# A change to a kernel

A Trainium2 kernel in Tile. Each change is traced through the code before it is run; then its result is given, and at the end why.

## The inputs

From the reference program:

~~~python
kernel_name = 'mk_conv_preact_d2_conv_nchw32_5b27bc'
~~~

The reference program's inputs, by name, type and shape:

~~~text
x: float32 [8, 32, 128, 128]
L0_conv_dct_w: float32 [256, 8, 1, 1]
L0_conv_w1: float32 [256, 256, 1, 1]
L0_conv_w2: float32 [256, 1, 3, 3]
L0_conv_w3: float32 [256, 256, 1, 1]
L0_conv_w4: float32 [256, 1, 3, 3]
L0_conv_w5: float32 [256, 256, 1, 1]
L0_conv_w6: float32 [256, 1, 3, 3]
L0_conv_inv_dct_w: float32 [256, 8, 1, 1]
L0_conv_agg_w: float32 [32, 256, 1, 1]
L1_conv_kernel: float32 [5, 5]
~~~

## The kernel

This version passes the check below.

~~~python
from collections import deque
from contextlib import ExitStack
import concourse.bass as bass
import concourse.tile as tile
from concourse import mybir
from concourse._compat import with_exitstack
F32 = mybir.dt.float32
BF16 = mybir.dt.bfloat16
U32 = mybir.dt.uint32
AF = mybir.ActivationFunctionType
ALU = mybir.AluOpType
ORDERED = {mybir.EngineType.PE, mybir.EngineType.DVE, mybir.EngineType.Activation}
P = 128
C, K, H, W = 32, 8, 128, 128
CK = C * K
NO = 25
R = 8
NS = H // R
TW = 12
NT = 11
QW = TW + 4
HR = 38
HX = W + 4
EPS = 1e-5
TAPS = (
    (-1, 0, 1, -1),
    (None, -1, 0, 1),
    (0, 1, -1, 0),
    (1, None, None, None),
)
C_ID = 2
C_B = 132
C_G = C_B + 152
C_G2 = C_G + 128
C_M32 = C_G2 + 32
C_M16 = C_M32 + 32
C_Q = C_M16 + 16
C_BASE = C_Q + 1
C_N = C_BASE + 4
@with_exitstack
def bm3d_conv_preact(
    ctx: ExitStack,
    tc: tile.TileContext,
    x: bass.AP,
    dct_w: bass.AP,
    w1: bass.AP,
    w2: bass.AP,
    w3: bass.AP,
    w4: bass.AP,
    w5: bass.AP,
    w6: bass.AP,
    inv_w: bass.AP,
    agg_w: bass.AP,
    k5: bass.AP,
    consts: bass.AP,
    out: bass.AP,
):
    nc = tc.nc
    NB = x.shape[0]
    const = ctx.enter_context(tc.tile_pool(name="const", bufs=1))
    cst = const.tile([P, C_N], F32, name="cst")
    nc.sync.dma_start(cst, consts)
    ident = cst[:, C_ID : C_ID + P]
    lw1 = const.tile([P, 2, CK], F32, name="lw1")
    lw3 = const.tile([P, 2, CK], F32, name="lw3")
    lw5 = const.tile([P, 2, CK], F32, name="lw5")
    ldct = const.tile([P, 2, P], F32, name="ldct")
    lagg = const.tile([P, 2, C], F32, name="lagg")
    dwd = const.tile([P, 3, 3, 4, 3, C], F32, name="dwd")
    tb = [const.tile([P, 4, 3, W], F32, name=f"t{i}") for i in range(3)]
    tv = [const.tile([P, R + 2, W + 2], F32, name=f"tv{i}") for i in range(3)]
    for t in tv:
        nc.gpsimd.memset(t, 0.0)
    dwv = const.tile([P, 3, 9], F32, name="dwv")
    for n, w in enumerate((w2, w4, w6)):
        nc.sync.dma_start(dwv[:, n], w[P:CK].rearrange("p o a b -> p (o a b)"))
    band = const.tile([P, 5, P], F32, name="band")
    ones = const.tile([C, P], F32, name="ones")
    nc.gpsimd.memset(ones, 1.0)
    neg = const.tile([P, 60], F32, name="neg")
    nc.vector.memset(neg, 0.0)
    nc.vector.tensor_copy(neg[:, 28:32], cst[:, C_B + 24 : C_B + 24 + P : 32])
    inner = const.tile([P, 2], F32, name="inner")
    for i in range(2):
        nc.vector.tensor_reduce(
            inner[:, i : i + 1],
            cst[:, C_M32 + 3 * i : C_M32 + C : 4],
            axis=mybir.AxisListType.X,
            op=ALU.add,
        )
    nc.vector.tensor_scalar(inner, inner, -1.0, 1.0, op0=ALU.mult, op1=ALU.add)
    with tc.tile_pool(name="setup", bufs=1) as sp, tc.tile_pool(
        name="setup_ps", bufs=2, space=bass.MemoryType.PSUM
    ) as spp:
        dwt = sp.tile([P, 3, 4, 9], F32, name="dwt")
        for n, w in enumerate((w2, w4, w6)):
            for g in range(4):
                nc.sync.dma_start(
                    dwt[C * g : C * (g + 1), n],
                    w[:P].rearrange("(q c) o a b -> c q (o a b)", c=C),
                )
            nc.vector.memset(dwd[0:C, n, 1], 0.0)
            for u in range(4):
                for g in range(4):
                    s = slice(C * g, C * (g + 1))
                    dy = TAPS[u][g]
                    if dy is None:
                        continue
                    to = dwd[s, n, u] if u < 3 else tb[n][s, :, 0, : 3 * C].rearrange(
                        "p q (d c) -> p q d c", c=C
                    )
                    nc.vector.tensor_tensor(
                        to,
                        cst[s, C_M32 : C_M32 + C]
                        .unsqueeze(1)
                        .unsqueeze(1)
                        .to_broadcast([C, 4, 3, C]),
                        dwt[s, n, :, 3 * dy + 3 : 3 * dy + 6]
                        .unsqueeze(3)
                        .to_broadcast([C, 4, 3, C]),
                        ALU.mult,
                    )
        wide = {}
        for name, w in (("w1", w1), ("w3", w3), ("w5", w5)):
            t = sp.tile([P, 2, CK], F32, name=f"nat_{name}", tag=f"nat_{name}")
            nc.sync.dma_start(t, w.rearrange("(m p) i a b -> p m (i a b)", p=P))
            if name == "w1":
                nat, t = t, sp.tile([P, 2, CK], F32, name="w1_kc")
                for m in range(2):
                    nc.vector.tensor_copy(
                        t[:, m].rearrange("p (k c) -> p k c", c=C),
                        nat[:, m].rearrange("p (c k) -> p k c", k=K),
                    )
            wide[name] = t
        for name, dst in (("w1", lw1), ("w3", lw3), ("w5", lw5)):
            for g in range(2):
                ps = spp.tile([P, CK], F32, name=f"ps_{name}_{g}", tag="ps")
                for m in range(2):
                    src = wide[name][:, m, g * P : (g + 1) * P]
                    nc.tensor.transpose(ps[:, m * P : (m + 1) * P], src, ident)
                nc.scalar.copy(dst[:, g], ps)
        dq = sp.tile([P, 2, K], F32, name="dq")
        for k in range(K):
            for m in range(2):
                nc.sync.dma_start(
                    dq[16 * k : 16 * (k + 1), m],
                    dct_w.rearrange("(m c i) k a b -> k m c (i a b)", m=2, i=K)[k, m],
                )
        m16 = sp.tile([P, 16], F32, name="m16")
        nc.vector.tensor_add(
            m16, cst[:, C_M32 : C_M32 + 16], cst[:, C_M32 + 16 : C_M32 + C]
        )
        for m in range(2):
            nc.vector.tensor_tensor(
                ldct[:, m].rearrange("p (c i) -> p c i", i=K),
                m16.unsqueeze(2).to_broadcast([P, 16, K]),
                dq[:, m].unsqueeze(1).to_broadcast([P, 16, K]),
                ALU.mult,
            )
        iv = sp.tile([P, 2, K], F32, name="iv")
        nc.sync.dma_start(iv, inv_w.rearrange("(m p) k a b -> p m (k a b)", p=P))
        ag = sp.tile([C, CK], F32, name="ag")
        nc.sync.dma_start(ag, agg_w.rearrange("c i a b -> c (i a b)"))
        for m in range(2):
            ib = sp.tile([P, P], F32, name=f"ib_{m}", tag="ib")
            nc.vector.tensor_tensor(
                ib.rearrange("p (c k) -> p c k", k=K),
                cst[:, C_M16 : C_M16 + 16].unsqueeze(2).to_broadcast([P, 16, K]),
                iv[:, m].unsqueeze(1).to_broadcast([P, 16, K]),
                ALU.mult,
            )
            ps = spp.tile([P, C], F32, name=f"ps_ag_{m}", tag="ps")
            nc.tensor.transpose(ps, ag[:, m * P : (m + 1) * P], ident[:C, :C])
            agt = sp.tile([P, C], F32, name=f"agt_{m}", tag="agt")
            nc.scalar.copy(agt, ps)
            ps2 = spp.tile([P, C], F32, name=f"ps_ia_{m}", tag="ps")
            nc.tensor.matmul(ps2, ib, agt, start=True, stop=True)
            nc.scalar.copy(lagg[:, m], ps2)
        kb = sp.tile([P, 25], F32, name="kb")
        nc.sync.dma_start(kb, k5.rearrange("a b -> (a b)").partition_broadcast(P))
        for dx in range(5):
            nc.vector.tensor_scalar(
                band[:, dx], cst[:, 0:P], kb[:, dx : dx + 1], None, op0=ALU.mult
            )
            for i in range(1, 5):
                nc.vector.scalar_tensor_tensor(
                    band[:, dx],
                    cst[:, i : i + P],
                    kb[:, 5 * i + dx : 5 * i + dx + 1],
                    band[:, dx],
                    op0=ALU.mult,
                    op1=ALU.add,
                )
    keep = ctx.enter_context(tc.tile_pool(name="keep", bufs=1))
    xnp = ctx.enter_context(tc.tile_pool(name="xn", bufs=1))
    xbp = ctx.enter_context(tc.tile_pool(name="xb", bufs=2))
    accp = ctx.enter_context(tc.tile_pool(name="acc", bufs=1))
    work = ctx.enter_context(tc.tile_pool(name="work", bufs=2))
    dram = ctx.enter_context(
        tc.tile_pool(name="dram", bufs=2, space=bass.MemoryType.DRAM)
    )
    ps_dw = ctx.enter_context(
        tc.tile_pool(name="ps_dw", bufs=1, space=bass.MemoryType.PSUM)
    )
    ps_x = ctx.enter_context(
        tc.tile_pool(name="ps_x", bufs=5, space=bass.MemoryType.PSUM)
    )
    ps_d = ctx.enter_context(
        tc.tile_pool(name="ps_d", bufs=1, space=bass.MemoryType.PSUM)
    )
    dsum = keep.tile([P, R + 2, W + 2], F32, name="dsum")
    nc.gpsimd.memset(dsum, 0.0)
    xtd, xbd, idxd, x1d, stats = {}, {}, {}, {}, {}
    queues = {"D": deque(), "A": deque(), "P": deque()}
    def push(task):
        want = next(task, None)
        if want:
            queues[want[0]].append((want[1], task))
    def run(which, credit=1e9):
        q, took = queues[which], 0.0
        for _ in range(len(q) if which != "D" else 1000):
            if not q or took >= credit:
                break
            cost, task = q.popleft()
            took += cost
            push(task)
        return took
    def inverse_std(dst, var, tmp):
        nc.vector.tensor_scalar(tmp, var, EPS, None, op0=ALU.add)
        yield "A", 0
        nc.scalar.activation(tmp, tmp, AF.Sqrt)
        yield "D", 0.1
        nc.vector.reciprocal(dst, tmp)
    def group_stats(mv, name):
        lhsT = cst[:, C_G : C_G + P]
        mr = work.tile([P, 2], F32, name=f"mr_{name}", tag="mr")
        tmp = work.tile([P, 2], F32, name=f"tmp_{name}", tag="stmp")
        yield "P", 0
        pm = ps_x.tile([P, 512], F32, name=f"pm_{name}", tag="x")
        nc.tensor.matmul(pm[:, 0:1], lhsT, mv[:, 0:1], start=True, stop=True)
        nc.scalar.copy(mr[:, 0:1], pm[:, 0:1])
        yield "D", 0.3
        nc.vector.tensor_sub(tmp[:, 0:1], mv[:, 0:1], mr[:, 0:1])
        nc.vector.scalar_tensor_tensor(
            tmp[:, 1:2], tmp[:, 0:1], tmp[:, 0:1], mv[:, 1:2], op0=ALU.mult, op1=ALU.add
        )
        yield "P", 0
        pv = ps_x.tile([P, 512], F32, name=f"pv_{name}", tag="x")
        nc.tensor.matmul(pv[:, 0:1], lhsT, tmp[:, 1:2], start=True, stop=True)
        nc.scalar.copy(tmp[:, 0:1], pv[:, 0:1])
        yield "D", 0.2
        yield from inverse_std(mr[:, 1:2], tmp[:, 0:1], tmp[:, 0:1])
        return mr
    def prep(b):
        xn = xnp.tile([P, HR, HX], F32, name=f"xn_{b}", tag="xn")
        for rg in range(4):
            s = slice(C * rg, C * (rg + 1))
            lo = 32 * rg - 3
            a, z = max(lo, 0), min(lo + HR, H)
            nc.sync.dma_start(xn[s, a - lo : z - lo, 2 : 2 + W], x[b, :, a:z, :])
            for r in range(HR):
                y = lo + r
                if y < 0 or y >= H:
                    y = min(max(y, 0), H - 1)
                    nc.sync.dma_start(
                        xn[s, r : r + 1, 2 : 2 + W], x[b, :, y : y + 1, :]
                    )
        yield "P", 0
        yield "D", 5.5
        st = work.tile([P, 8, 6], F32, name=f"st_{b}", tag="st")
        for i in range(8):
            nc.vector.bn_stats(
                st[:, i], xn[:, 3 + 4 * i : 7 + 4 * i, 2 : 2 + W]
            )
        mv = work.tile([P, 2], F32, name=f"mv_{b}", tag="mv")
        nc.vector.bn_aggr(mv, st.rearrange("p a b -> p (a b)"))
        yield "A", 0
        nc.scalar.copy(xn[:, :, 0:2], xn[:, :, 2:3].to_broadcast([P, HR, 2]))
        nc.scalar.copy(
            xn[:, :, 2 + W :], xn[:, :, 1 + W : 2 + W].to_broadcast([P, HR, 2])
        )
        mr = yield from group_stats(mv, f"a{b}")
        nc.vector.tensor_scalar(
            xn, xn, mr[:, 0:1], mr[:, 1:2], op0=ALU.subtract, op1=ALU.mult
        )
        push(sources(b, xn))
        idx = work.tile([P, 4, 8, K, 4], U32, name=f"idx_{b}", tag="idx", bufs=1)
        left = [32]
        for i in range(5):
            nr = 8 if i < 4 else 2
            wc = W // 2 if i < 4 else W
            halves = [W // wc]
            for x0 in range(0, W, wc):
                pd = ps_d.tile([P, 512], F32, name=f"pd_{b}_{i}_{x0}", tag="pd")
                seen = set()
                for o2 in range(13, NO, 2):
                    yield "D", 1.7
                    push(
                        squares(b, i, pd, seen, xn, o2, 8 * i + 2, nr, x0, wc, halves, idx, left)
                    )
    def sources(b, xn):
        xl = dram.tile([H, W, C], F32, name=f"xl_{b}", tag="xl")
        for r in range(0, 32, 4):
            yield "P", 0
            pt = ps_x.tile([P, 4, P], F32, name=f"px_{b}_{r}", tag="x")
            for q in range(4):
                nc.tensor.transpose(pt[:, q], xn[:, 3 + r + q, 2 : 2 + W], ident)
            xs = work.tile([P, 4, P], F32, name=f"xs_{b}_{r}", tag="xs")
            nc.scalar.copy(xs, pt)
            for q in range(4):
                nc.gpsimd.dma_start(
                    xl.rearrange("(g r) x c -> r x g c", g=4)[r + q],
                    xs[:, q].rearrange("p (g c) -> p g c", c=C),
                )
        xt = xtd[b] = dram.tile([H, QW, NT, C], F32, name=f"xtd_{b}", tag="xtd")
        for j in range(QW):
            ta, tz = (1 if j < 2 else 0), (NT if j < 10 else NT - 1)
            xa = TW * ta + j - 2
            nc.gpsimd.dma_start(
                xt[:, j, ta:tz], xl[:, xa : xa + TW * (tz - ta - 1) + 1 : TW]
            )
        for ja, jz, t, at in ((0, 2, 0, 0), (10, QW, NT - 1, W - 1)):
            nc.gpsimd.dma_start(
                xt[:, ja:jz, t], xl[:, at : at + 1].to_broadcast([H, jz - ja, C])
            )
    def squares(b, i, pd, seen, xn, o2, a, nr, x0, wc, halves, idx, left):
        ds = []
        for e in range(2):
            o = o2 + e
            dy, dx = o // 5 - 2, o % 5 - 2
            cs, n = x0 - max(dx, 0) + 2, wc + abs(dx)
            df = work.tile([P, R + 2, 66], F32, name=f"df_{b}_{i}_{x0}_{o}", tag="df", bufs=4)
            if n * (nr + dy) > (R + 2) * 66:
                raise ValueError("df")
            d = df.rearrange("p r c -> p (r c)")[:, : (nr + dy) * n].rearrange(
                "p (r c) -> p r c", c=n
            )
            nc.vector.tensor_sub(
                d,
                xn[:, a - dy : a + nr, cs : cs + n],
                xn[:, a : a + nr + dy, cs + dx : cs + dx + n],
            )
            k = (o2 - 13) // 2
            ds.append((2 if e == 0 else 0, k + e, dy, max(dx, 0), d))
            ds.append((1 if e else 3, 5 - k, 0, max(-dx, 0), d))
        yield "A", 0
        nc.scalar.activation(ds[0][4], ds[0][4], AF.Square)
        nc.scalar.activation(ds[2][4], ds[2][4], AF.Square)
        yield "P", 0
        for j, at, r0, c0, d in ds:
            nc.tensor.matmul(
                pd[C * j : C * (j + 1), : nr * wc],
                neg[:, 28 - 4 * at : 60 - 4 * at],
                d[:, r0 : r0 + nr, c0 : c0 + wc],
                start=j not in seen,
                stop=o2 == 23,
                skip_group_check=True,
            )
            seen.add(j)
        if o2 < 23:
            return
        if i and x0 == 0:
            nc.scalar.copy(dsum[:, 0:2, 1 : 1 + W], dsum[:, 8:10, 1 : 1 + W])
        if i == 0:
            cuts = [(0, 1, inner[:, 0:1]), (1, nr, 1.0)]
        elif i == 4:
            cuts = [(0, 1, 1.0), (1, 2, inner[:, 1:2])]
        else:
            cuts = [(0, nr, 1.0)]
        for u, v, scale in cuts:
            nc.scalar.activation(
                dsum[:, 2 + u : 2 + v, 1 + x0 : 1 + x0 + wc],
                pd[:, u * wc : v * wc].rearrange("p (r w) -> p r w", w=wc),
                AF.Copy,
                scale=scale,
            )
        halves[0] -= 1
        if halves[0]:
            return
        yield "D", 4.6
        j0 = 2 if i == 0 else 0
        nj = (2 if i == 4 else 8) - j0
        v = work.tile([P, R, W + 2], F32, name=f"v_{b}_{i}", tag="v", bufs=1)
        cost = work.tile([P, R, W], F32, name=f"cost_{b}_{i}", tag="cost", bufs=1)
        nc.vector.tensor_add(
            v[:, :nj], dsum[:, j0 : j0 + nj], dsum[:, j0 + 1 : j0 + 1 + nj]
        )
        nc.vector.tensor_add(v[:, :nj], v[:, :nj], dsum[:, j0 + 2 : j0 + 2 + nj])
        nc.vector.tensor_add(cost[:, :nj], v[:, :nj, 0:W], v[:, :nj, 1 : 1 + W])
        nc.vector.tensor_add(cost[:, :nj], cost[:, :nj], v[:, :nj, 2 : 2 + W])
        for h in range(0, nj, 4):
            yield "P", 0
            hr = min(4, nj - h)
            pt = ps_x.tile([P, 4, P], F32, name=f"pt_{b}_{i}_{h}", tag="x")
            for q in range(hr):
                nc.tensor.transpose(pt[:, q], cost[:, h + q], ident)
            ct = work.tile([P, 4, P], F32, name=f"ct_{b}_{i}_{h}", tag="ct")
            for j, (o, n) in enumerate(((12, 7), (0, 6), (13, 6), (1, 6))):
                nc.scalar.copy(
                    ct[:, :hr, 4 * o : 4 * o + 8 * n - 4]
                    if n == 1
                    else ct[:, :hr].rearrange("p h (z r) -> p h z r", r=4)[:, :, o : o + 2 * n - 1 : 2],
                    pt[:, :hr, C * j : C * j + 4 * n].rearrange("p h (a r) -> p h a r", r=4),
                )
            mx = work.tile([P, 16, K], F32, name=f"mx_{b}_{i}_{h}", tag="mx")
            for q in range(hr):
                yield "D", 1.85
                y = 8 * i - 2 + j0 + h + q
                for rg in range(4):
                    c25 = ct[:, q, rg : rg + 4 * NO - 3 : 4]
                    nc.vector.max(mx[:, 4 * q + rg], c25)
                    nc.vector.max_index(
                        idx[:, rg, y // 4, :, y % 4], mx[:, 4 * q + rg], c25
                    )
                left[0] -= 1
                if not left[0]:
                    push(places(b, idx))
    def places(b, idx):
        dst = idxd[b] = dram.tile([32, K * 4, W], BF16, name=f"idxd_{b}", tag="idxd")
        for rg in range(4):
            yield "D", 2.6
            o = work.tile([P, 256], F32, name=f"o_{b}_{rg}", tag="lin_o", bufs=1)
            ct = work.tile([P, 256], F32, name=f"cn_{b}_{rg}", tag="lin_c", bufs=1)
            nc.vector.tensor_copy(o, idx[:, rg].rearrange("p s k y -> p (s k y)"))
            nc.vector.tensor_scalar(ct, o, 5.0, None, op0=ALU.is_ge)
            for lim in (10.0, 15.0, 20.0):
                nc.vector.scalar_tensor_tensor(
                    ct, o, lim, ct, op0=ALU.is_ge, op1=ALU.add
                )
            nc.vector.scalar_tensor_tensor(
                o, ct, float(QW - 5), o, op0=ALU.mult, op1=ALU.add
            )
            o3 = o.rearrange("p (s y) -> p s y", y=4)
            nc.vector.tensor_tensor(
                o3,
                o3,
                cst[:, C_BASE : C_BASE + 4].unsqueeze(1).to_broadcast([P, 64, 4]),
                ALU.add,
            )
            yield "P", 0
            for h in range(2):
                pt = ps_x.tile([P, 512], F32, name=f"pi_{b}_{rg}_{h}", tag="x")
                nc.tensor.transpose(pt[:, :P], o[:, h * P : (h + 1) * P], ident)
                li = work.tile([P, P], BF16, name=f"li_{b}_{rg}_{h}", tag="li")
                nc.scalar.copy(li, pt[:, :P])
                s = 8 * rg + 4 * h
                nc.gpsimd.dma_start(
                    dst[s : s + 4].rearrange("s k x -> (s k) x"), li
                )
        ready.add(b)
    ready = set()
    xbs, xts, ibs, selss = {}, {}, {}, {}
    def gather_load(b, s4, g):
        if g == 0:
            xt = xts[b, s4] = work.tile([P, NT, C], F32, name=f"xt_{b}_{s4}", tag="xt")
            ys = [min(max(4 * s4 - 2 + r, 0), H - 1) for r in range(8)]
            if ys[7] - ys[0] == 7:
                nc.sync.dma_start(
                    xt.rearrange("p t c -> p (t c)"),
                    xtd[b][ys[0] : ys[0] + 8].rearrange("r x t c -> (r x) (t c)"),
                )
            else:
                for r, y in enumerate(ys):
                    nc.sync.dma_start(
                        xt[QW * r : QW * (r + 1)].rearrange("p t c -> p (t c)"),
                        xtd[b][y].rearrange("x t c -> x (t c)"),
                    )
        for k2 in range(2):
            ib = work.tile(
                [P, 2, 4, W], BF16, name=f"ib_{b}_{s4}_{g}_{k2}", tag="ib", bufs=4
            )
            k0 = 4 * g + 2 * k2
            nc.sync.dma_start(
                ib.rearrange("p k y x -> p (k y x)"),
                idxd[b][s4, 4 * k0 : 4 * k0 + 8]
                .rearrange("k x -> (k x)")
                .partition_broadcast(P),
            )
            ibs[b, s4, g, k2] = ib
    def gather_select(b, s4, g):
        for k2 in range(2):
            sel = work.tile(
                [P, 2, 4, W], F32, name=f"sel_{b}_{s4}_{g}_{k2}", tag="sel", bufs=4
            )
            nc.vector.tensor_scalar(
                sel, ibs.pop((b, s4, g, k2)), cst[:, C_Q : C_Q + 1], None, op0=ALU.is_equal
            )
            selss[b, s4, g, k2] = sel
    def gather_pixels(b, s4, g):
        n, h = s4 // 2, s4 % 2
        if h == 0 and g == 0:
            xbs[b, n] = xbp.tile([P, 2, R, W], F32, name=f"xb_{b}_{n}", tag="xb")
        xb, xt = xbs[b, n], xts[b, s4]
        sels = [selss.pop((b, s4, g, k2)) for k2 in range(2)]
        pg = ps_x.tile([P, 4, W], F32, name=f"pg_{b}_{s4}_{g}", tag="x")
        for t in range(NT):
            xa, xz = TW * t, min(TW * (t + 1), W)
            for j in range(4):
                nc.tensor.matmul(
                    pg[C * j : C * (j + 1), :, xa:xz],
                    xt[:, t],
                    sels[j // 2][:, j % 2, :, xa:xz],
                    start=True,
                    stop=True,
                )
        nc.scalar.copy(xb[:, g, 4 * h : 4 * h + 4], pg)
        if h == 1 and g == 1:
            nc.sync.dma_start(xbd[b][:, :, R * n : R * (n + 1)], xb)
    def rows_before_t(i, b, n):
        t = tb[i - 1]
        if n < NS:
            nc.sync.dma_start(t[64:P, :, 0], t[64:P, :, 2])
        else:
            nc.gpsimd.memset(t[64:P, :, 0], 0.0)
    def rows_before_v(i, b, n):
        v = tv[i - 1]
        if n < NS:
            nc.sync.dma_start(v[:, 0:2], v[:, R : R + 2])
        else:
            nc.gpsimd.memset(v[:, 0 : i + 1], 0.0)
    def pointwise_v(i, b, n, lhsT, src):
        v = tv[i - 1]
        if n == NS:
            nc.gpsimd.memset(v[:, i + 1 : 6], 0.0)
        r0, r1 = (i - 1 if n == 0 else 0), (R if n < NS else i - 1)
        for h in range(0, r1, 4):
            hr = min(4, r1 - h)
            ps = ps_x.tile([P, 4, W], F32, name=f"pv{i}_{b}_{n}_{h}", tag="x")
            for g in range(2):
                nc.tensor.matmul(
                    ps[:, :hr],
                    lhsT[:, g, P:CK],
                    src(g)[:, h : h + hr],
                    start=g == 0,
                    stop=g == 1,
                )
            a = max(h, r0)
            nc.scalar.copy(v[:, 2 + a : 2 + h + hr, 1 : 1 + W], ps[:, a - h : hr])
    def pointwise_t(i, b, n, lhsT, src):
        t = tb[i - 1]
        nb = 2 if n < NS else 1
        if n == NS and i == 1:
            nc.gpsimd.memset(t[:, :, 1], 0.0)
            return
        for q in range(2):
            if q:
                yield 1
            ps = ps_x.tile([P, 2, 2, W], F32, name=f"p{i}_{b}_{n}_{q}", tag="x")
            for e in range(2):
                s = slice(C * (2 * q + e), C * (2 * q + e + 1))
                for g in range(2):
                    rows = src(g)
                    for r in range(4):
                        nc.tensor.matmul(
                            ps[C * r : C * (r + 1), e, :nb],
                            lhsT[:, g, s],
                            rows[:, r : r + 4 * nb - 3 : 4],
                            start=g == 0,
                            stop=g == 1,
                        )
            nc.scalar.copy(t[:, 2 * q : 2 * q + 2, 1 : 1 + nb], ps[:, :, :nb])
        yield 1
        if n == 0:
            for r in range(i - 1):
                nc.gpsimd.memset(t[C * r : C * (r + 1), :, 1], 0.0)
        elif n == NS:
            for r in range(i - 1, 4):
                nc.gpsimd.memset(t[C * r : C * (r + 1), :, 1], 0.0)
    def depthwise_v(i, b, n):
        v = tv[i - 1]
        nr = R if n < NS else 4
        out_ = accp.tile([P, R, W], F32, name=f"acc{i}_{b}_{n}_1", tag=f"acc{i}1")
        acc = out_[:, :nr]
        for k, (dy, dx) in enumerate(
            ((1, 1), (0, 0), (0, 1), (0, 2), (1, 0), (1, 2), (2, 0), (2, 1), (2, 2))
        ):
            tap = dwv[:, i - 1, 3 * dy + dx : 3 * dy + dx + 1]
            rows = v[:, dy : dy + nr, dx : dx + W]
            if k == 0:
                nc.scalar.activation(acc, rows, AF.Copy, scale=tap)
                yield out_
            else:
                nc.vector.scalar_tensor_tensor(
                    acc, rows, tap, acc, op0=ALU.mult, op1=ALU.add
                )
        yield
        nc.scalar.activation(acc, acc, funcs[i - 1])
        rows_before_v(i, b, n)
    def depthwise_t(i, b, n):
        t = tb[i - 1]
        nb = 2 if n < NS else 1
        pt = [
            ps_dw.tile([P, 2, 2, W], F32, name=f"pw{i}_{b}_{n}_{e}", tag=f"dw{e}")
            for e in range(2)
        ]
        taps = dwd[:, i - 1]
        for parts in (
            [(0, 1, 0, 96, taps[:, 0], 1)],
            [(1, 1, 0, P, taps[:, 1], 1)],
            [(0, 0, 0, 64, taps[:, 2], 1), (1, 0, 64, P, taps[:, 2], 0)],
            [(0, 0, 96, P, taps[:, 0], 0), (1, 0, 0, C, None, 1)],
        ):
            for dx in (0, -1, 1):
                xa, xz = max(0, -dx), min(W, W - dx)
                for j in range(4):
                    for e, h, lo, hi, w_, blk in parts:
                        if w_ is None:
                            lhsT = t[lo:hi, j, 0, C * (dx + 1) : C * (dx + 2)]
                        else:
                            lhsT = w_[lo:hi, j, dx + 1]
                        nc.tensor.matmul(
                            pt[e][C * j : C * (j + 1), h, :nb, xa:xz],
                            lhsT,
                            t[lo:hi, j, blk : blk + nb, xa + dx : xz + dx],
                            start=h == 1 and dx == 0,
                            stop=True,
                            skip_group_check=True,
                        )
        yield
        yield
        yield
        acc = accp.tile([P, R, W], F32, name=f"acc{i}_{b}_{n}_0", tag=f"acc{i}0")
        rows = acc.rearrange("p (k e) w -> p e k w", e=4)
        for e in range(2):
            o = rows[:, 1:3, :nb] if e == 0 else rows[:, 0:4:3, :nb]
            nc.scalar.activation(o, pt[e][:, :, :nb], funcs[i - 1])
        rows_before_t(i, b, n)
        accs[i, b, n][0] = acc
    def final_load(b, n):
        j0, j1 = (3, R) if n == 0 else (0, R if n < NS else 3)
        ya, yz = R * n - 3 + j0, R * n - 3 + j1
        whole = j1 - j0 == R
        nr, nw = (2, W) if whole else (j1 - j0, C)
        xr = work.tile([P, 2 * W], F32, name=f"xr_{b}_{n}", tag="xr")
        xr = xr[:, : nr * nw].rearrange("p (r w) -> p r w", w=nw)
        for j in range(4):
            ra = ya + 2 * j if whole else ya
            xa = 0 if whole else C * j
            nc.sync.dma_start(
                xr[C * j : C * (j + 1)], x[b, :, ra : ra + nr, xa : xa + nw]
            )
        xf = xbp.tile([P, 2, R, W], F32, name=f"xf_{b}_{n}", tag="xf", bufs=1)
        src = xbd[b].rearrange("(j m c) g y x -> g m j c y x", j=4, m=2)
        for g in range(2):
            for m in range(2):
                nc.sync.dma_start(
                    xf[64 * g : 64 * (g + 1), m, j0:j1], src[g, m, :, :, ya:yz]
                )
        return xr, xf, j0, j1
    def final_dct(b, n, acc, xf, j0, j1):
        for r0 in range(0, R, 4):
            a, z = max(r0, j0), min(r0 + 4, j1)
            if a >= z:
                continue
            for m in range(2):
                ps = ps_x.tile([P, 4, W], F32, name=f"pc_{b}_{n}_{m}_{r0}", tag="x")
                nc.tensor.matmul(
                    ps[:, : z - a], ldct[:, m], xf[:, m, a:z], start=True, stop=True
                )
                nc.vector.tensor_mul(acc[m][:, a:z], acc[m][:, a:z], ps[:, : z - a])
                yield 1
    def final_add(b, n, acc, xr, j0, j1):
        ya = R * n - 3 + j0
        whole = j1 - j0 == R
        nr, nw = (2, W) if whole else (j1 - j0, C)
        pa = ps_x.tile([P, 512], F32, name=f"pa_{b}_{n}", tag="x")
        pa = pa[:, : nr * nw].rearrange("p (r w) -> p r w", w=nw)
        for m in range(2):
            for j in range(4):
                ra = 2 * j if whole else j0
                xa = 0 if whole else C * j
                nc.tensor.matmul(
                    pa[C * j : C * (j + 1)],
                    lagg[:, m],
                    acc[m][:, ra : ra + nr, xa : xa + nw],
                    start=m == 0,
                    stop=m == 1,
                )
        nc.vector.tensor_add(xr, xr, pa)
        nc.vector.bn_stats(stats[b][:, n], xr)
        for j in range(4):
            ra = ya + 2 * j if whole else ya
            xa = 0 if whole else C * j
            nc.gpsimd.dma_start(
                x1d[b][:, ra : ra + nr, xa : xa + nw], xr[C * j : C * (j + 1)]
            )
    def layer1(b):
        yield "D", 0.2
        mv = work.tile([P, 2], F32, name=f"mv1_{b}", tag="mv1")
        nc.vector.bn_aggr(mv, stats[b].rearrange("p a b -> p (a b)"))
        mr = yield from group_stats(mv, f"b{b}")
        dg = work.tile([C, 2, C], F32, name=f"dg_{b}", tag="dg")
        for i in range(2):
            nc.vector.tensor_scalar(
                dg[:, i], ident[:C, :C], mr[:C, i : i + 1], None, op0=ALU.mult
            )
        yield "P", 0
        pb = ps_x.tile([P, 512], F32, name=f"pb_{b}", tag="x")
        nc.tensor.matmul(
            pb[:, : 2 * C], ones, dg.rearrange("p a b -> p (a b)"), start=True, stop=True
        )
        bc = work.tile([P, 2, C], F32, name=f"bc_{b}", tag="bc")
        nc.scalar.copy(bc.rearrange("p a b -> p (a b)"), pb[:, : 2 * C])
        xys = {}
        def load(c):
            if c < C:
                xys[c] = work.tile([P, 4, W], F32, name=f"xy_{b}_{c}", tag="xy")
                nc.sync.dma_start(xys[c], x1d[b][c : c + 4].rearrange("c y x -> y c x"))
        load(0)
        for c in range(0, C, 4):
            yield "D", 1.4
            xy = xys.pop(c)
            xm = work.tile([P, 4, W], F32, name=f"xm_{b}_{c}", tag="xm", bufs=1)
            for i in range(4):
                nc.vector.tensor_scalar(
                    xm[:, i],
                    xy[:, i],
                    bc[:, 0, c + i : c + i + 1],
                    bc[:, 1, c + i : c + i + 1],
                    op0=ALU.subtract,
                    op1=ALU.mult,
                )
            load(c + 4)
            yield "P", 0
            ps = ps_x.tile([P, 4, W], F32, name=f"p5_{b}_{c}", tag="x")
            for n, dx in enumerate((0, -2, -1, 1, 2)):
                xa, xz = max(0, -dx), min(W, W - dx)
                nc.tensor.matmul(
                    ps[:, :, xa:xz],
                    band[:, dx + 2],
                    xm[:, :, xa + dx : xz + dx],
                    start=n == 0,
                    stop=n == 4,
                )
            yield "D", 0.7
            nc.vector.tensor_add(xy, xy, ps)
            nc.gpsimd.dma_start(out[b, c : c + 4].rearrange("c y x -> y c x"), xy)
        done.add(b)
    done = set()
    steps = [(b, n) for b in range(NB) for n in range(NS + 1)]
    units = [
        (b, 2 * n + h, g) if n < NS else None
        for b, n in steps
        for h in range(2)
        for g in range(2)
    ]
    lws, funcs = (lw1, lw3, lw5), (AF.Relu, AF.Relu, AF.Sigmoid)
    accs, fins = {}, {}
    def unit(stage, u):
        if 0 <= u < len(units) and units[u]:
            stage(*units[u])
    def source(i, b, n):
        src = xbs.pop((b, n), None) if i == 1 else accs.pop((i - 1, b, n))
        return (lambda g: src[:, g]) if i == 1 else (lambda g: src[g])
    total = 5.5 + 3.3 + 54 * 1.7 + 5 * 4.6 + 32 * 1.85 + 4 * 2.6 + 8 * 2.1
    owed = [0.0]
    def tick(i):
        owed[0] += total / (NS - 0.6) * (0.4 if i == 0 else 0.2)
        owed[0] -= run("D", owed[0]) if owed[0] > 0 else 0
        owed[0] = min(owed[0], 6.0)
    def until(cond, credit):
        while not cond():
            run("D", credit)
            run("A")
            run("P")
    with tc.manual_schedule(engines=ORDERED):
        push(prep(0))
        until(lambda: 0 in ready, 4.0)
        xbd[0] = dram.tile([P, 2, H, W], F32, name="xbd_0", tag="xbd")
        for i in range(3):
            nc.gpsimd.memset(tb[i][64:P, :, 0], 0.0)
        for u in range(6):
            unit(gather_load, u)
            unit(gather_select, u - 1)
            unit(gather_pixels, u - 2)
        u = 4
        dt = dv = iter(())
        for s in range(len(steps) + 2):
            if s < len(steps):
                b, n = steps[s]
                if n == 0 and b + 1 < NB:
                    push(prep(b + 1))
                if n == NS - 1 and b + 1 < NB:
                    until(lambda: b + 1 in ready, 4.0)
                    xbd[b + 1] = dram.tile([P, 2, H, W], F32, name=f"xbd_{b+1}", tag="xbd")
            for i in (3, 2, 1, 0):
                si = s - (i - 1 if i else 2)
                live = 0 <= si < len(steps)
                parts = iter(())
                new_v = iter(())
                if live:
                    bi, ni = steps[si]
                if live and i:
                    src = source(i, bi, ni)
                    pointwise_v(i, bi, ni, lws[i - 1], src)
                    new_v = depthwise_v(i, bi, ni)
                    accs[i, bi, ni] = [None, next(new_v)]
                    parts = pointwise_t(i, bi, ni, lws[i - 1], src)
                elif live:
                    if ni == 0:
                        x1d[bi] = dram.tile([C, H, W], F32, name=f"x1d_{bi}", tag="x1d")
                        stats[bi] = work.tile([P, NS + 1, 6], F32, name=f"stat_{bi}", tag="stat")
                    xr, xf, j0, j1 = fins.pop(si)
                    parts = final_dct(bi, ni, accs[3, bi, ni], xf, j0, j1)
                if s < len(steps):
                    unit(gather_select, u + 1)
                    unit(gather_load, u + 2)
                    tick(i)
                next(new_v, None)
                for _ in parts:
                    pass
                for _ in range(3):
                    next(dt, None)
                if s < len(steps):
                    unit(gather_pixels, u)
                    u += 1
                run("A")
                next(dv, None)
                next(dt, None)
                dv = new_v
                dt = depthwise_t(i, bi, ni) if live and i else iter(())
                run("P")
                if live and not i:
                    final_add(bi, ni, accs.pop((3, bi, ni)), xr, j0, j1)
                    if ni == NS:
                        push(layer1(bi))
                if not i and 0 <= s - 1 < len(steps):
                    fins[s - 1] = final_load(*steps[s - 1])
        until(lambda: NB - 1 in done, 4.0)
_INS = [
    "x",
    "L0_conv_dct_w",
    "L0_conv_w1",
    "L0_conv_w2",
    "L0_conv_w3",
    "L0_conv_w4",
    "L0_conv_w5",
    "L0_conv_w6",
    "L0_conv_inv_dct_w",
    "L0_conv_agg_w",
    "L1_conv_kernel",
]
def _constants():
    import numpy as np
    c = np.zeros((P, C_N), np.float32)
    p = np.arange(P)
    c[p, C_ID + p] = 1.0
    c[p, C_B + 32 * (p // 32) + 24] = -1.0
    pair = (p % 32) // 2
    c[:, C_G : C_G + P] = (pair[:, None] == pair[None, :]) / 8.0
    c[:C, C_G2 : C_G2 + C] = (pair[:C, None] == pair[None, :C]) / 2.0
    c[p, C_M32 + p % 32] = 1.0
    c[p, C_M16 + p // 8] = 1.0
    c[:, C_Q] = p
    c[:, C_BASE : C_BASE + 4] = (p % TW)[:, None] + QW * np.arange(4)[None, :]
    return c
def kernel(**inputs):
    import numpy as _np
    import concourse.bacc as _bacc
    import concourse.tile as _tile
    from concourse import mybir as _mybir
    from concourse.bass_utils import run_bass_kernel_spmd as _run
    nc = _bacc.Bacc("TRN2", target_bir_lowering=False, num_devices=1)
    arrays, args = {}, []
    given = {name: inputs[name] for name in _INS}
    given["consts"] = _constants()
    for name, a in given.items():
        a = _np.ascontiguousarray(a)
        arrays[f"in_{name}_dram"] = a
        args.append(
            nc.dram_tensor(
                f"in_{name}_dram", a.shape, _mybir.dt.from_np(a.dtype), kind="ExternalInput"
            ).ap()
        )
    shape = given["x"].shape
    args.append(
        nc.dram_tensor("out_0_dram", shape, _mybir.dt.float32, kind="ExternalOutput").ap()
    )
    with _tile.TileContext(nc) as tc:
        bm3d_conv_preact(tc, *args)
    r = _run(nc, [arrays], core_ids=[0])
    return r.results[0]["out_0_dram"]
~~~

## The check

Each version is built for the chip and then run in the instruction-level simulator with its race detector on. The run must end, and the outputs must be finite and agree with the reference within bounds. A version can fail by a data race, a semaphore race, a deadlock, NaN or inf, wrong values, a read of memory that it has not written, or a refusal by the build. The simulator fills memory that was never written with NaN and refuses most reads of bytes that still belong to an earlier tile. Tile gives a tile its slot at its first write; tiles of one tag take their slots in the order in which the code first writes them, while other ready work may be reordered; a deadlock over slots is found when the kernel is built. The race detector takes semaphore waits and drains, with what follows from them, as order. Queue order serves between TensorE's matmuls and transposes, except in the row-tile case below; on another engine it does not order a compute instruction's write after an earlier compute instruction's read, whatever the distance. It also counts as data races, when nothing orders them, two engines on one PSUM bank and 32-partition quadrant, reads included; two matmuls from different row tiles of one tiling mode into one bank and quadrant; and two Pool instructions in which different Q7 cores both read or both write the same 16 partitions, the cores being counted from each operand's start partition. A wait on an engine's compute instruction covers its earlier compute instructions. Most reads of SBUF or PSUM bytes last written under another tensor's name are refused, padding included.

## Change 1, to the kernel above

~~~diff
--- before.py
+++ after.py
@@ -4,6 +4,7 @@
 import concourse.tile as tile
 from concourse import mybir
 from concourse._compat import with_exitstack
+SYNC = mybir.DependencyInfo(mybir.DependencyClass.Sync, mybir.DependencyReason.DATA)
 F32 = mybir.dt.float32
 BF16 = mybir.dt.bfloat16
 U32 = mybir.dt.uint32
@@ -22,12 +23,6 @@
 HR = 38
 HX = W + 4
 EPS = 1e-5
-TAPS = (
-    (-1, 0, 1, -1),
-    (None, -1, 0, 1),
-    (0, 1, -1, 0),
-    (1, None, None, None),
-)
 C_ID = 2
 C_B = 132
 C_G = C_B + 152
@@ -80,6 +75,9 @@
     neg = const.tile([P, 60], F32, name="neg")
     nc.vector.memset(neg, 0.0)
     nc.vector.tensor_copy(neg[:, 28:32], cst[:, C_B + 24 : C_B + 24 + P : 32])
+    nplace = const.tile([P, 1], F32, name="nplace")
+    nc.vector.tensor_scalar(nplace, cst[:, C_Q : C_Q + 1], -1.0, None, op0=ALU.mult)
+    fenced = const.tile([P, 1], F32, name="fenced")
     inner = const.tile([P, 2], F32, name="inner")
     for i in range(2):
         nc.vector.tensor_reduce(
@@ -99,27 +97,16 @@
                     dwt[C * g : C * (g + 1), n],
                     w[:P].rearrange("(q c) o a b -> c q (o a b)", c=C),
                 )
-            nc.vector.memset(dwd[0:C, n, 1], 0.0)
-            for u in range(4):
-                for g in range(4):
-                    s = slice(C * g, C * (g + 1))
-                    dy = TAPS[u][g]
-                    if dy is None:
-                        continue
-                    to = dwd[s, n, u] if u < 3 else tb[n][s, :, 0, : 3 * C].rearrange(
-                        "p q (d c) -> p q d c", c=C
-                    )
-                    nc.vector.tensor_tensor(
-                        to,
-                        cst[s, C_M32 : C_M32 + C]
-                        .unsqueeze(1)
-                        .unsqueeze(1)
-                        .to_broadcast([C, 4, 3, C]),
-                        dwt[s, n, :, 3 * dy + 3 : 3 * dy + 6]
-                        .unsqueeze(3)
-                        .to_broadcast([C, 4, 3, C]),
-                        ALU.mult,
-                    )
+            for dy in range(3):
+                nc.vector.tensor_tensor(
+                    dwd[:, n, dy],
+                    cst[:, C_M32 : C_M32 + C]
+                    .unsqueeze(1)
+                    .unsqueeze(1)
+                    .to_broadcast([P, 4, 3, C]),
+                    dwt[:, n, :, 3 * dy : 3 * dy + 3].unsqueeze(3).to_broadcast([P, 4, 3, C]),
+                    ALU.mult,
+                )
         wide = {}
         for name, w in (("w1", w1), ("w3", w3), ("w5", w5)):
             t = sp.tile([P, 2, CK], F32, name=f"nat_{name}", tag=f"nat_{name}")
@@ -203,7 +190,7 @@
         tc.tile_pool(name="ps_dw", bufs=1, space=bass.MemoryType.PSUM)
     )
     ps_x = ctx.enter_context(
-        tc.tile_pool(name="ps_x", bufs=5, space=bass.MemoryType.PSUM)
+        tc.tile_pool(name="ps_x", bufs=3, space=bass.MemoryType.PSUM)
     )
     ps_d = ctx.enter_context(
         tc.tile_pool(name="ps_d", bufs=1, space=bass.MemoryType.PSUM)
@@ -482,9 +469,14 @@
             sel = work.tile(
                 [P, 2, 4, W], F32, name=f"sel_{b}_{s4}_{g}_{k2}", tag="sel", bufs=4
             )
-            nc.vector.tensor_scalar(
-                sel, ibs.pop((b, s4, g, k2)), cst[:, C_Q : C_Q + 1], None, op0=ALU.is_equal
-            )
+            ib = ibs.pop((b, s4, g, k2))
+            if k2:
+                nc.scalar.activation(ib, ib, AF.Square, bias=nplace)
+                nc.scalar.activation(sel, ib, AF.Relu, scale=-1.0, bias=1.0)
+            else:
+                nc.vector.tensor_scalar(
+                    sel, ib, cst[:, C_Q : C_Q + 1], None, op0=ALU.is_equal
+                )
             selss[b, s4, g, k2] = sel
     def gather_pixels(b, s4, g):
         n, h = s4 // 2, s4 % 2
@@ -503,7 +495,7 @@
                     start=True,
                     stop=True,
                 )
-        nc.scalar.copy(xb[:, g, 4 * h : 4 * h + 4], pg)
+        since.append(nc.scalar.copy(xb[:, g, 4 * h : 4 * h + 4], pg))
         if h == 1 and g == 1:
             nc.sync.dma_start(xbd[b][:, :, R * n : R * (n + 1)], xb)
     def rows_before_t(i, b, n):
@@ -535,7 +527,7 @@
                     stop=g == 1,
                 )
             a = max(h, r0)
-            nc.scalar.copy(v[:, 2 + a : 2 + h + hr, 1 : 1 + W], ps[:, a - h : hr])
+            since.append(nc.scalar.copy(v[:, 2 + a : 2 + h + hr, 1 : 1 + W], ps[:, a - h : hr]))
     def pointwise_t(i, b, n, lhsT, src):
         t = tb[i - 1]
         nb = 2 if n < NS else 1
@@ -558,7 +550,7 @@
                             start=g == 0,
                             stop=g == 1,
                         )
-            nc.scalar.copy(t[:, 2 * q : 2 * q + 2, 1 : 1 + nb], ps[:, :, :nb])
+            since.append(nc.scalar.copy(t[:, 2 * q : 2 * q + 2, 1 : 1 + nb], ps[:, :, :nb]))
         yield 1
         if n == 0:
             for r in range(i - 1):
@@ -589,41 +581,35 @@
     def depthwise_t(i, b, n):
         t = tb[i - 1]
         nb = 2 if n < NS else 1
-        pt = [
-            ps_dw.tile([P, 2, 2, W], F32, name=f"pw{i}_{b}_{n}_{e}", tag=f"dw{e}")
-            for e in range(2)
-        ]
-        taps = dwd[:, i - 1]
-        for parts in (
-            [(0, 1, 0, 96, taps[:, 0], 1)],
-            [(1, 1, 0, P, taps[:, 1], 1)],
-            [(0, 0, 0, 64, taps[:, 2], 1), (1, 0, 64, P, taps[:, 2], 0)],
-            [(0, 0, 96, P, taps[:, 0], 0), (1, 0, 0, C, None, 1)],
-        ):
+        pt = ps_dw.tile([P, 4, 512], F32, name=f"pw{i}_{b}_{n}", tag="dw")
+        for dy in (0, 1, -1):
+            after = (since or [fence()])[0] if dy else None
             for dx in (0, -1, 1):
                 xa, xz = max(0, -dx), min(W, W - dx)
-                for j in range(4):
-                    for e, h, lo, hi, w_, blk in parts:
-                        if w_ is None:
-                            lhsT = t[lo:hi, j, 0, C * (dx + 1) : C * (dx + 2)]
-                        else:
-                            lhsT = w_[lo:hi, j, dx + 1]
-                        nc.tensor.matmul(
-                            pt[e][C * j : C * (j + 1), h, :nb, xa:xz],
-                            lhsT,
-                            t[lo:hi, j, blk : blk + nb, xa + dx : xz + dx],
-                            start=h == 1 and dx == 0,
+                for r in range(4):
+                    e = (r - dy + 1) % 4
+                    blk = (e > 0) + (e - 1 + dy - r + 4 * (e == 0)) // 4
+                    for j in range(4):
+                        to = pt[C * j : C * (j + 1), e, : nb * W]
+                        mm = nc.tensor.matmul(
+                            to.rearrange("p (k w) -> p k w", w=W)[:, :, xa:xz],
+                            dwd[C * r : C * (r + 1), i - 1, dy + 1, j, dx + 1],
+                            t[C * r : C * (r + 1), j, blk : blk + nb, xa + dx : xz + dx],
+                            start=dy == 0 and dx == 0,
                             stop=True,
                             skip_group_check=True,
                         )
-        yield
-        yield
-        yield
+                        if after:
+                            tc.add_manual_dep(mm.ins, after.ins.name, SYNC)
+                            after = None
+            since.clear()
+            yield 1
         acc = accp.tile([P, R, W], F32, name=f"acc{i}_{b}_{n}_0", tag=f"acc{i}0")
-        rows = acc.rearrange("p (k e) w -> p e k w", e=4)
-        for e in range(2):
-            o = rows[:, 1:3, :nb] if e == 0 else rows[:, 0:4:3, :nb]
-            nc.scalar.activation(o, pt[e][:, :, :nb], funcs[i - 1])
+        nc.scalar.activation(
+            acc.rearrange("p (k e) w -> p e k w", e=4)[:, :, :nb],
+            pt[:, :, : nb * W].rearrange("p e (k w) -> p e k w", w=W),
+            funcs[i - 1],
+        )
         rows_before_t(i, b, n)
         accs[i, b, n][0] = acc
     def final_load(b, n):
@@ -763,6 +749,11 @@
             run("D", credit)
             run("A")
             run("P")
+    since = []
+    def fence():
+        ps = ps_x.tile([P, 512], F32, name=nc.get_next_instruction_name(), tag="x")
+        nc.tensor.matmul(ps[:, 0:1], ident, ident[:, 0:1], start=True, stop=True)
+        return nc.scalar.copy(fenced, ps[:, 0:1])
     with tc.manual_schedule(engines=ORDERED):
         push(prep(0))
         until(lambda: 0 in ready, 4.0)
@@ -790,6 +781,7 @@
                 new_v = iter(())
                 if live:
                     bi, ni = steps[si]
+                next(dt, None)
                 if live and i:
                     src = source(i, bi, ni)
                     pointwise_v(i, bi, ni, lws[i - 1], src)
@@ -807,11 +799,18 @@
                     unit(gather_load, u + 2)
                     tick(i)
                 next(new_v, None)
+                if not i:
+                    if s < len(steps):
+                        unit(gather_pixels, u)
+                        u += 1
+                    for _ in range(2):
+                        next(parts, None)
+                if next(dt, None) and not i:
+                    since.append(fence())
                 for _ in parts:
                     pass
-                for _ in range(3):
-                    next(dt, None)
-                if s < len(steps):
+                next(dt, None)
+                if i and s < len(steps):
                     unit(gather_pixels, u)
                     u += 1
                 run("A")
~~~

### Trace

1. Hunks in order.
- `SYNC`: a Sync/DATA dependency object. `TAPS` is removed.
- `nplace` [128,1] = −p. `fenced` [128,1] is new.
- `dwd[:, n, dy]` now holds diagonal taps on all four quadrants. The setup writes to `tb` and the `dwd` memset go.
- `ps_x` bufs go from 5 to 3.
- `gather_select`: `k2=1` moves to ScalarE (Square, then Relu).
- Three ScalarE PSUM copies are recorded in `since`.
- `depthwise_t`: one tile `pt` [128,4,512], tag `dw`, K=32 row-tiled matmuls, a manual dependency, one yield per `dy`, one activation.
- `since` and `fence()` are new.
- Main loop: the `next(dt)` calls move, and `gather_pixels` moves up for `i == 0`.

2. PSUM space. `pt` is 4·512·4 B = 8 KiB, 4 banks. With `ps_x` 3 and `ps_d` 1 the total is 8 of 8. Index `e` is one whole bank. Each `x` tile in the loop is read by a copy or a vector op traced directly after its matmuls. In `layer1`, `p5` is held across `yield "D"`: one slot, with two left to cycle.

3. Can holding `p5` deadlock with three slots? Slots cycle or come from the free pool. A later `x` tile that needs the slot of `p5` would wait on `tensor_add(xy, xy, ps)`, traced at a later `run("D")`. In `final_dct`, `pc` tiles are read by DVE `tensor_mul`, which sits in DVE order. `p5` is written in `run("P")`. Next come `final_add` (`pa`, read by DVE at once) when `i == 0`, then `pointwise_v` (two tiles, read by ScalarE), then `tick`. With a free pool two slots keep cycling, since none of those readers waits on the `p5` add. Closed on the free pool.

4. Selector. `ib` holds (idx − p)² in bf16. It is 0 only at idx = p and at least 1 otherwise, so `Relu(1 − ·)` gives 1 or 0. `nplace` is written in setup before any read.

5. Row mapping. `t` quadrant r, block 1+k holds row 4k+r. Block 0 holds the previous rows −2, −1 on quadrants 2, 3. Bank e holds output row 4k+e, centred on row e−1.
- dy=0: r=0: e=1, blk=1+0=1. r=1: e=2, blk 1. r=2: e=3, blk 1. r=3: e=0, blk=0+(−1−3+4)//4=0, row −1. Correct.
- dy=1: r=0: e=0, blk=(−1+1+4)//4=1, row 0. r=1..3: e=r, blk 1+0, row e. Correct.
- dy=−1: r=0: e=2, blk 1, row 0. r=1: e=3, row 1. r=2: e=0, blk=(−1−1−2+4)//4=0, row −2. r=3: e=1, blk=1+(−4)//4=0, row −1. Correct.
Block 0 is read only on partitions 64–127, which the memset and `rows_before_t` write. `dwd[..., dy+1, j, dx+1]` is tap 3(dy+1)+dx+1. `start` is set once per bank × quadrant (dy=0, dx=0, full width), as the Trainium skill, PSUM — Partial Sum Buffer, requires. The activation covers all four `e`.

6. Does the moved tracing change what `t` holds? `dt` of stage i is advanced during the next stage's slot: top `next` gives dy=0, the middle one dy=1, the one after `parts` dy=−1, the one after `run("A")` the activation. The next slot writes another `tb`, or none at `i == 0`. `source(i)` needs `accs[i-1][0]` from one full step earlier. `final_dct` needs `accs[3]` from three slots earlier. Both are finished.

7. The new hazard. Within one `dy` each bank has one row tile. Across `dy` it changes: bank 0 gets r=3, then 0, then 2. The check counts two matmuls from different row tiles of one tiling mode into one bank and quadrant as a race unless a wait or a drain orders them. The needed chain is: group dy, then a later PE matmul, then a ScalarE copy that waits on it, then the first matmul of the next group. A wait on a PE instruction covers earlier ones. `since.clear()` runs before each `yield`, so `since[0]` is the first copy traced after the group.

8. Slot i=2, or i=1 with n<NS, live. After dy=0, `pointwise_v` traces matmuls and a copy, which becomes `after`. For i=2 and n=NS, r1=i−1 is 1, so one trip exists. After dy=1, `pointwise_t` supplies a copy. Slot i=1, n=NS: r1=0 and `pointwise_t` returns early, so `since` is empty and `fence()` is called inline both times. A slot i=2 or 1 that is not live does the same. Slot i=0: `gather_pixels` or the inline fence sits after dy=0. After dy=1, `next(dt, None)` returns 1 and a fence is appended. Every gap has a copy.

9. Does the manual edge point the right way? The line is `tc.add_manual_dep(mm.ins, after.ins.name, SYNC)`. The API form takes an instruction object and a name. `issue_after(ins)` is described as an edge to `ins` from each instruction queued behind it, so the first argument is the one that waits. The matmul waits on the copy. With the Sync class this is a semaphore wait on PE.

10. Does a wait on the first matmul cover the rest of the group? First of dy=1: r=0, bank 0, j=0, and it waits. The later ones, r=1 into bank 1, sit behind it on the PE queue. The detector takes waits with what follows from them as order, and a wait blocks the sequencer for everything behind it. The earlier group is complete by then. Covered.

11. Other row-tile pairs. Within a group, all three `dx` passes keep each bank on one r. Between successive `pt` tiles, with bufs=1, dy=0 of the new tile waits on the release after the activation, which waited on the last dy=−1 matmul. Is that activation ordered after all 144 matmuls? Tile tracks them as writers of `pt`, and matmuls complete in program order by the Trainium skill, TensorE: Matmul & The Clock Gate. After the setup the `pt` banks are used by no other tag.

12. Deadlock from the new edges? The copy precedes the matmul in trace order, and all three ordered engines follow trace order. Each new wait points backward. Inline `fence()` is traced before the group's first matmul. `fenced` has only ScalarE writes to one tile, tracked by Tile. Its operands `ident` and `ident[:, 0:1]` are fp32 SBUF, and a one-column output matches `group_stats`.

13. Operand legality. `lhsT` and `rhs` both start at partition 32r, the output at 32j: tile (32r, 32j). Output size is at most 256 fp32 inside one bank. The four-bank activation read has 1024 elements in dims e, k, w. The Trainium skill, Advanced Engine Details and Errata, says trn2 allows several banks in one read. The builder's handling of `add_manual_dep` is not printed.

14. Weighing. The values, the PSUM count and the written-before-read checks close. The riskiest access is the change of row tile on each `pt` bank between `dy` groups. It is closed by `tc.add_manual_dep(mm.ins, after.ins.name, SYNC)` together with `since.clear()` and the fence fallback. A smaller risk is slot pressure with three `x` slots. The forecast is a pass.

Verdict before the run: it passes the check (chance of passing: 66 in 100).

### Result

The version deadlocked.

~~~text
DeadlockException: Deadlock detected!
Tile xn_3_32890 (needed by I-32891, InstDMACopy from kernel.py::247) is waiting for a slot of tag 'xn' of pool 'xn' (bufs=1); all of that tag's slots are held by xn_2_16878.
Tile xf_1_10_28488 (needed by I-28489, InstDMACopy from kernel.py::632) is waiting for a slot of tag 'xf' of pool 'xb' (bufs=1); all of that tag's slots are held by xf_1_9_27531.
Tile xr_1_11_29425 (needed by I-29426, InstDMACopy from kernel.py::625) is waiting for a slot of tag 'xr' of pool 'work' (bufs=2); all of that tag's slots are held by xr_1_10_28483, xr_1_9_27526.
Tile df_2_4_0_15_28281 (needed by I-28282, InstTensorTensor from kernel.py::325) is waiting for a slot of tag 'df' of pool 'work' (bufs=4); all of that tag's slots are held by df_2_3_64_23_28272, df_2_3_64_24_28274, df_2_4_0_13_28277, df_2_4_0_14_28279.
Tile ib_1_27_1_0_28679 (needed by I-28680, InstDMACopy from kernel.py::460) is waiting for a slot of tag 'ib' of pool 'work' (bufs=4); all of that tag's slots are held by ib_1_26_1_0_28268, ib_1_26_1_1_28270, ib_1_27_0_0_28510, ib_1_27_0_1_28512.
Tile xt_1_28_28955 (needed by I-28956, InstDMACopy from kernel.py::445) is waiting for a slot of tag 'xt' of pool 'work' (bufs=2); all of that tag's slots are held by xt_1_26_27997, xt_1_27_28508.
Tile pc_1_9_1_4_28393 (needed by I-28394, InstMatmult from kernel.py::643) is waiting for a slot of tag 'x' of pool 'ps_x' (bufs=3); all of that tag's slots are held by pc_1_9_0_0_28332, pc_1_9_0_4_28390, pc_1_9_1_0_28335.
If the tiles on a line above must be live at the same time, raise bufs= for their tag or give some of them another tag.
  line 878, in kernel: with _tile.TileContext(nc) as tc:
~~~

## Trying a fix

The `x` line is central: `pc_1_9_1_4` needs a fourth slot, while three earlier `pc` tiles fill the three slots. Each awaits its `tensor_mul` on the vector engine. In slot `i == 0`, `tick(i)` traced three `squares` units first. They need six `df` tiles against four buffers, so `df_2_4_0_15` waits for the matmuls of `df_2_3_64_23`, traced only in `run("P")`. On the tensor queue those stand behind the fourth `pc` matmul; on the vector queue the multiplications stand behind the blocked subtraction. The cycle closes. Changing `ps_x` from 5 to 3 set it off: four `pc` tiles formerly fitted. A repair must put the multiplications before the tick's subtractions. Adding slots would exceed eight banks. The other lines are consequences.

~~~diff
--- before.py
+++ after.py
@@ -798,5 +798,6 @@
                     unit(gather_select, u + 1)
                     unit(gather_load, u + 2)
-                    tick(i)
+                    if i:
+                        tick(i)
                 next(new_v, None)
                 if not i:
@@ -810,4 +811,6 @@
                 for _ in parts:
                     pass
+                if not i and s < len(steps):
+                    tick(i)
                 next(dt, None)
                 if i and s < len(steps):
~~~

For `i == 0`, all four `pc` multiplications now precede the new subtractions, so their slots cycle before `run("P")`. Tensor order, matmul groups, fences and the eight-bank total stay unchanged, and credits and task order stay the same. Even a held `p5` leaves two cycling slots. The remaining risk is a pile of `px`, `pt` and `p5` inside `run("P")` ahead of blocked `squares` matmuls, or a race in the row-tile groups that the deadlock hid. A pass is more likely. Chance of passing: 72 in 100.

The patched version passed the check.

The run confirms that the vector order in slot `i == 0` decided the deadlock; the patched version was not run on a chip. It does not show that no `df` wait on later tensor work remains. For this schedule the patch cures the fault and keeps the whole change. It gives up tracing the tick's vector work ahead of the `pc` multiplications. Another place to mend is `tick`, by capping the `squares` units between two `run("P")` calls at two, which four `df` slots hold. So the sentence that a repair must put the multiplications before the tick's subtractions was too strong.

## Why change 1 failed

The rule comes from the code: `tc.manual_schedule(engines=ORDERED)` holds TensorE, VectorE and ScalarE to traced order, so a slot wait blocks everything behind it. `run("D")` stops only once `took >= credit`, so the `df` overrun was possible in the original kernel too. Its `bufs=5` protected it, with room for all the `pc` tiles of a step and one spare. The Trainium skill, PSUM — Partial Sum Buffer, states that VectorE's queue is strict FIFO and that matmuls run in program order.

On a chip. The build stops while the instructions are being ordered, so no program exists and nothing reaches a chip.

The trace in hindsight. Step 3 asked the right kind of question about the wrong tile. It followed `p5`, noted that "`pc` tiles are read by DVE `tensor_mul`, which sits in DVE order", and ended "Closed on the free pool." It did not count the `pc` tiles of a step against the slots, nor ask what stands on DVE ahead of those `tensor_mul`.

Step 2's "read by a copy or a vector op traced directly after its matmuls" took traced next for able to run next. Step 12's "Each new wait points backward" holds for the manual edges, but skipped the existing forward wait on `df` slots.

No step visited the `df` tiles of `squares`, and step 3 named `tick` without counting its credit: 210.0/15.4·0.4, about 5.45, against a cost of 1.7 a pair. The printed `tag="df", bufs=4` and `tick(i)` placed before `parts`, with `run("P")` after, would have shown the cycle. The patched version moves that one placement. Step 14 ranked slot pressure as the smaller risk.

To carry over. When a change lowers `bufs` of a PSUM tag under a fixed engine order, count the tiles of that tag whose readers stand together behind one point of one engine's order, even where other tiles of the tag, such as the fence's here, are written between them. Then check whether an earlier instruction on that engine waits for a slot of another tag that only later-traced TensorE work frees.
